# A change to a kernel

A Trainium2 kernel in Tile. Each change is traced through the code before it is run; then its result is given, and at the end why.

## The reference

~~~python
import numpy as np
import jax
import jax.numpy as jnp
def _softmax(x, axis=-1):
    return jax.nn.softmax(x, axis=axis)
def _gelu(x):
    return jax.nn.gelu(x, approximate=True)
def _silu(x):
    return jax.nn.silu(x)
def _sigmoid(x):
    return jax.nn.sigmoid(x)
def _layernorm(x, axis=-1, eps=1e-05):
    m = jnp.mean(x, axis=axis, keepdims=True)
    v = jnp.var(x, axis=axis, keepdims=True)
    return (x - m) / jnp.sqrt(v + eps)
def _scatter_add(tgt, idx, src, axis=0):
    return tgt.at[idx].add(src)
def _segment_sum(src, seg, n):
    return jax.ops.segment_sum(src, seg, n)
kernel_name = 'mk_flamingo_gated_d1_seqx_r2_f318de'
def setup_inputs(seed: int=0):
    np.random.seed(seed)
    _w = jnp.asarray
    def _rec_inputs():
        import jax
        import jax.numpy as jnp
        _rk = jax.random.key(seed)
        x = -0.000125 + 0.9999 * jax.random.normal(jax.random.fold_in(_rk, 1), (8, 512, 2048), jnp.float32)
        _lenS = 512 - jax.random.randint(jax.random.fold_in(_rk, 7), (8,), 0, max(1, 512 // 4) + 1, jnp.int32)
        _lenS2 = 512 - jax.random.randint(jax.random.fold_in(_rk, 8), (8,), 0, max(1, 512 // 4) + 1, jnp.int32)
        _ctx_4096P = jax.random.normal(jax.random.fold_in(_rk, 11), (8, 16, 2048), jnp.float32)
        _ctx_4096c = jax.random.dirichlet(jax.random.fold_in(_rk, 511), 0.3 * jnp.ones((16,), jnp.float32), (8, 512))
        _ctx_4096t = jnp.einsum('bsk,bkd->bsd', _ctx_4096c, _ctx_4096P)
        _ctx_4096t = _ctx_4096t * jax.lax.rsqrt(jnp.mean(jnp.square(_ctx_4096t)) + 1e-12) * 0.953939
        ctx_4096 = -1.52775e-05 + 0.999936 * (_ctx_4096t + 0.3 * jax.random.normal(jax.random.fold_in(_rk, 611), (8, 512, 2048), jnp.float32))
        _validS = jnp.arange(512)[None, :] < _lenS[:, None]
        _validS2 = jnp.arange(512)[None, :] < _lenS2[:, None]
        _causal = jnp.tril(jnp.ones((512, 512), dtype=bool))
        mask_Bx1x4096_ff1 = jnp.where(jnp.ones((8, 1, 2048), dtype=bool), 1.0, 0.0).astype(jnp.float32)
        _g = jax.random.normal(jax.random.fold_in(_rk, 9001), (2, 1), jnp.float32)
        _g = jnp.sign(_g) * jnp.maximum(jnp.abs(_g), 1.0) + (_g == 0) * 1.0
        g_xattn = _g[0]
        g_ffn = _g[1]
        return (x, ctx_4096, mask_Bx1x4096_ff1, g_xattn, g_ffn)
    x, ctx_4096, mask_Bx1x4096_ff1, g_xattn, g_ffn = _rec_inputs()
    def _L0_xattn_setup():
        import jax, jax.numpy as jnp
        import numpy as np
        W = 128
        H = 8
        D = 512
        DK = D // 2
        def _to_patches(x):
            b, d, s = x.shape
            np_ = s // W
            return x.reshape(b, d, np_, W).transpose(0, 2, 1, 3).reshape(b * np_, d, W)
        key = jax.random.key(seed)
        ks = jax.random.split(key, 10)
        B, S = (8, 2048)
        qk = jax.random.normal(ks[0], (B, D, S), dtype=jnp.float32)
        v = jax.random.normal(ks[1], (B, D, S), dtype=jnp.float32)
        masks = jnp.ones((B, 1, S), dtype=jnp.float32)
        sc = 1.0 / np.sqrt(D)
        Wq = jax.random.normal(ks[2], (DK, D), dtype=jnp.float32) * sc
        bq = jnp.zeros((DK,), dtype=jnp.float32)
        Wk = jax.random.normal(ks[3], (DK, D), dtype=jnp.float32) * sc
        bk = jnp.zeros((DK,), dtype=jnp.float32)
        Wv = jax.random.normal(ks[4], (DK, D), dtype=jnp.float32) * sc
        bv = jnp.zeros((DK,), dtype=jnp.float32)
        Wo = jax.random.normal(ks[5], (D, DK), dtype=jnp.float32) * (1.0 / np.sqrt(DK))
        bo = jnp.zeros((D,), dtype=jnp.float32)
        return dict(qk=qk, v=v, masks=masks, Wq=Wq, bq=bq, Wk=Wk, bk=bk, Wv=Wv, bv=bv, Wo=Wo, bo=bo)
    _L0_xattn_all = _L0_xattn_setup()
    _L0_xattn_in = {k: v for k, v in _L0_xattn_all.items() if k in ('Wq', 'bq', 'Wk', 'bk', 'Wv', 'bv', 'Wo', 'bo')}
    del _L0_xattn_all
    def _L0_ffn_setup():
        import jax, jax.numpy as jnp
        import numpy as np
        K_TOP = 8
        key = jax.random.key(seed)
        k1, k2, k3 = jax.random.split(key, 3)
        B, S, H, E = (4, 2048, 2048, 64)
        hidden_states = jax.random.normal(k1, (B, S, H), dtype=jnp.float32)
        router_weight = jax.random.normal(k2, (E, H), dtype=jnp.float32)
        router_bias = jnp.zeros((E,), dtype=jnp.float32)
        expert_bias = jax.random.normal(k3, (E, H), dtype=jnp.float32) * 0.1
        return {'hidden_states': hidden_states, 'router_weight': router_weight, 'router_bias': router_bias, 'expert_bias': expert_bias}
    _L0_ffn_all = _L0_ffn_setup()
    _L0_ffn_in = {k: v for k, v in _L0_ffn_all.items() if k in ('router_weight', 'router_bias', 'expert_bias')}
    del _L0_ffn_all
    return {'x': x, 'ctx_4096': ctx_4096, 'mask_Bx1x4096_ff1': mask_Bx1x4096_ff1, 'g_xattn': g_xattn, 'g_ffn': g_ffn, 'L0_xattn_Wq': _L0_xattn_in['Wq'], 'L0_xattn_bq': _L0_xattn_in['bq'], 'L0_xattn_Wk': _L0_xattn_in['Wk'], 'L0_xattn_bk': _L0_xattn_in['bk'], 'L0_xattn_Wv': _L0_xattn_in['Wv'], 'L0_xattn_bv': _L0_xattn_in['bv'], 'L0_xattn_Wo': _L0_xattn_in['Wo'], 'L0_xattn_bo': _L0_xattn_in['bo'], 'L0_ffn_router_weight': _L0_ffn_in['router_weight'], 'L0_ffn_router_bias': _L0_ffn_in['router_bias'], 'L0_ffn_expert_bias': _L0_ffn_in['expert_bias']}
def reference(x, ctx_4096, mask_Bx1x4096_ff1, g_xattn, g_ffn, L0_xattn_Wq, L0_xattn_bq, L0_xattn_Wk, L0_xattn_bk, L0_xattn_Wv, L0_xattn_bv, L0_xattn_Wo, L0_xattn_bo, L0_ffn_router_weight, L0_ffn_router_bias, L0_ffn_expert_bias):
    import jax
    import jax.numpy as jnp
    def _L0_xattn_ref(qk, v, masks, Wq, bq, Wk, bk, Wv, bv, Wo, bo):
        import jax, jax.numpy as jnp
        import numpy as np
        W = 128
        H = 8
        D = 512
        DK = D // 2
        def _to_patches(x):
            b, d, s = x.shape
            np_ = s // W
            return x.reshape(b, d, np_, W).transpose(0, 2, 1, 3).reshape(b * np_, d, W)
        B, _, S = qk.shape
        np_ = S // W
        qp = _to_patches(qk)
        vp = _to_patches(v)
        mp = _to_patches(masks)
        q = jnp.einsum('ed,bdw->bew', Wq, qp) + bq[:, None]
        k = jnp.einsum('ed,bdw->bew', Wk, qp) + bk[:, None]
        val = jnp.einsum('ed,bdw->bew', Wv, vp) + bv[:, None]
        BN = q.shape[0]
        dh = DK // H
        qh = q.reshape(BN, H, dh, W)
        kh = k.reshape(BN, H, dh, W)
        vh = val.reshape(BN, H, dh, W)
        scores = jnp.einsum('bhdi,bhdj->bhij', qh, kh) / jnp.sqrt(jnp.asarray(dh, qh.dtype))
        scores = jnp.where(mp[:, :, None, :] > 0, scores, jnp.asarray(-1000000000.0, scores.dtype))
        attn = jax.nn.softmax(scores, axis=-1)
        o = jnp.einsum('bhij,bhdj->bhdi', attn, vh).reshape(BN, DK, W)
        o = jax.nn.gelu(o, approximate=False)
        out = jnp.einsum('de,bew->bdw', Wo, o) + bo[:, None]
        out = out.reshape(B, np_, D, W).transpose(0, 2, 1, 3).reshape(B, D, S)
        out = out * masks
        return out
    def _L0_ffn_ref(hidden_states, router_weight, router_bias, expert_bias):
        import jax, jax.numpy as jnp
        import numpy as np
        K_TOP = 8
        B, S, H = hidden_states.shape
        E = router_weight.shape[0]
        T = B * S
        flat = hidden_states.reshape(T, H)
        logits = jnp.einsum('th,eh->te', flat, router_weight) + router_bias
        scores = jax.nn.softmax(logits, axis=-1)
        topk_w, topk_idx = jax.lax.top_k(scores, K_TOP)
        w_sum = topk_w.sum(axis=-1, keepdims=True)
        w_dense = jnp.zeros((T, E), dtype=scores.dtype).at[jnp.arange(T)[:, None], topk_idx].add(topk_w)
        bias_mix = jnp.einsum('te,eh->th', w_dense, expert_bias)
        out = flat * w_sum + bias_mix
        return out.reshape(B, S, H)
    x = x + jnp.tanh(g_xattn[0]) * _L0_xattn_ref(_layernorm(x, axis=-1), ctx_4096, mask_Bx1x4096_ff1, L0_xattn_Wq, L0_xattn_bq, L0_xattn_Wk, L0_xattn_bk, L0_xattn_Wv, L0_xattn_bv, L0_xattn_Wo, L0_xattn_bo)
    x = x + jnp.tanh(g_ffn[0]) * _L0_ffn_ref(_layernorm(x, axis=-1), L0_ffn_router_weight, L0_ffn_router_bias, L0_ffn_expert_bias)
    return x
~~~

## The kernel

This version passes the check below.

~~~python
import math
from contextlib import ExitStack
import concourse.bass as bass
import concourse.tile as tile
from concourse import mybir
from concourse.masks import make_identity
from concourse._compat import with_exitstack
F32 = mybir.dt.float32
BF16 = mybir.dt.bfloat16
AF = mybir.ActivationFunctionType
ALU = mybir.AluOpType
AX = mybir.AxisListType
PSUM = bass.MemoryType.PSUM
P = 128
EPS = 1e-5
NEG = -1e9
def bf16_terms(value, n):
    import ml_dtypes
    terms = []
    for _ in range(n):
        t = float(ml_dtypes.bfloat16(value))
        terms.append(t)
        value -= t
    assert value == 0.0
    return terms
@with_exitstack
def flamingo_gated_kernel(
    ctx: ExitStack,
    tc: tile.TileContext,
    x: bass.AP,
    c: bass.AP,
    masks: bass.AP,
    g_xattn: bass.AP,
    g_ffn: bass.AP,
    wqT: bass.AP,
    bq: bass.AP,
    wkT: bass.AP,
    bk: bass.AP,
    wvT: bass.AP,
    bv: bass.AP,
    woT: bass.AP,
    bo: bass.AP,
    rwT: bass.AP,
    rb: bass.AP,
    eb: bass.AP,
    out: bass.AP,
):
    nc = tc.nc
    B, D, S = x.shape
    DK = wqT.shape[1]
    E = eb.shape[0]
    H = 8
    DH = DK // H
    W = P
    NM = D // P
    NE = DK // P
    HR = P // DH
    CW = 512
    NCH = S // CW
    NPC = CW // W
    NHALF = 2
    PH = NPC // NHALF
    HW = PH * W
    NST = S // 512
    NK = S // P
    scale = 1.0 / math.sqrt(DH)
    const = ctx.enter_context(tc.tile_pool(name="const", bufs=1))
    xpool = ctx.enter_context(tc.tile_pool(name="xpool", bufs=6))
    p2 = ctx.enter_context(tc.tile_pool(name="p2", bufs=2))
    small = ctx.enter_context(tc.tile_pool(name="small", bufs=3))
    ps_sc = ctx.enter_context(tc.tile_pool(name="ps_sc", bufs=2, space=PSUM))
    ps_tr = ctx.enter_context(tc.tile_pool(name="ps_tr", bufs=2, space=PSUM))
    ps_mm = ctx.enter_context(tc.tile_pool(name="ps_mm", bufs=3, space=PSUM))
    ps_av = ctx.enter_context(tc.tile_pool(name="ps_av", bufs=1, space=PSUM))
    def load_x(b):
        tiles = []
        for m in range(NM):
            xt = xpool.tile([P, S], F32, tag="x", name=f"x_{b}_{m}")
            nc.sync.dma_start(xt, x[b, m * P : (m + 1) * P, :])
            tiles.append(xt)
        return tiles
    xs_next = load_x(0)
    wq_sb = const.tile([P, NM, DK], F32, name="wq_sb")
    wk_sb = const.tile([P, NM, DK], F32, name="wk_sb")
    wv_sb = const.tile([P, NM, DK], F32, name="wv_sb")
    for t, src in ((wq_sb, wqT), (wk_sb, wkT), (wv_sb, wvT)):
        nc.scalar.dma_start(t, src.rearrange("(m p) e -> p m e", p=P))
    wo_sb = const.tile([P, NE, D], F32, name="wo_sb")
    nc.scalar.dma_start(wo_sb, woT.rearrange("(t p) d -> p t d", p=P))
    rw_sb = const.tile([P, NK, E], F32, name="rw_sb")
    nc.scalar.dma_start(rw_sb, rwT.rearrange("(k p) e -> p k e", p=P))
    eb_sb = const.tile([E, S], F32, name="eb_sb")
    nc.scalar.dma_start(eb_sb, eb)
    bq_sb = const.tile([P, NE], F32, name="bq_sb")
    bk_sb = const.tile([P, NE], F32, name="bk_sb")
    bo_sb = const.tile([P, NM], F32, name="bo_sb")
    with nc.allow_non_contiguous_dma(reason="short bias vectors onto partitions"):
        nc.scalar.dma_start(bq_sb, bq.rearrange("(t p) -> p t", p=P))
        nc.scalar.dma_start(bk_sb, bk.rearrange("(t p) -> p t", p=P))
        nc.scalar.dma_start(bo_sb, bo.rearrange("(t p) -> p t", p=P))
    bv_sb = const.tile([P, DK], F32, name="bv_sb")
    nc.scalar.dma_start(bv_sb, bv.partition_broadcast(P))
    rb_sb = const.tile([P, E], F32, name="rb_sb")
    nc.scalar.dma_start(rb_sb, rb.partition_broadcast(P))
    gates = const.tile([P, 2], F32, name="gates")
    nc.scalar.dma_start(gates[:, 0:1], g_xattn.partition_broadcast(P))
    nc.scalar.dma_start(gates[:, 1:2], g_ffn.partition_broadcast(P))
    tgates = const.tile([P, 2], F32, name="tgates")
    nc.scalar.activation(tgates, gates, AF.Tanh)
    bqs_sb = const.tile([P, NE], F32, name="bqs_sb")
    nc.vector.tensor_scalar_mul(bqs_sb, bq_sb, scale)
    ident = const.tile([P, P], F32, name="ident")
    make_identity(nc, ident)
    eps_sb = const.tile([P, 1], F32, name="eps_sb")
    nc.vector.memset(eps_sb, EPS)
    negw = const.tile([P, P], BF16, name="negw")
    nc.vector.memset(negw, 0.0)
    for i, t in enumerate(bf16_terms(NEG, 3)):
        nc.vector.memset(negw[32 * i : 32 * i + 1, :], t)
    kblk = []
    for hf in range(NHALF):
        kb = const.tile([P, NE, PH, HR, W], F32, name=f"kblk{hf}")
        nc.gpsimd.memset(kb, 0.0)
        kblk.append(kb)
    def rstd_of(mv, name):
        r = small.tile([P, NM], F32, tag="rstd", name=name)
        nc.scalar.activation(r, mv[:, :, 1], AF.Sqrt, bias=eps_sb)
        nc.vector.reciprocal(r, r)
        return r
    for b in range(B):
        xs = xs_next
        mv1 = small.tile([P, NM, 2], F32, tag="mv1", name=f"mv1_{b}")
        for m in range(NM):
            st = small.tile([P, NST, 6], F32, tag="st1", name=f"st1_{b}_{m}")
            for i in range(NST):
                nc.vector.bn_stats(st[:, i, :], xs[m][:, i * 512 : (i + 1) * 512])
            nc.vector.bn_aggr(mv1[:, m, :], st)
        rs1 = rstd_of(mv1, f"rs1_{b}")
        st2 = [
            small.tile([P, NCH, 6], F32, tag=f"st2_{m}", name=f"st2_{b}_{m}", bufs=2)
            for m in range(NM)
        ]
        for ch in range(NCH):
            cs = slice(ch * CW, (ch + 1) * CW)
            n = f"{b}_{ch}"
            cx = p2.tile([P, NM, CW], F32, tag="cx", name=f"cx_{n}")
            nc.sync.dma_start(cx, c[b, :, cs].rearrange("(m p) s -> p m s", p=P))
            mk = p2.tile([P, CW], F32, tag="mk", name=f"mk_{n}")
            nc.sync.dma_start(mk, masks[b, :, cs].to_broadcast([P, CW]))
            m01 = p2.tile([P, CW], F32, tag="m01", name=f"m01_{n}")
            nc.vector.tensor_scalar(m01, mk, 0.0, None, ALU.is_gt)
            mneg = p2.tile([P, CW], BF16, tag="mneg", name=f"mneg_{n}")
            nc.vector.tensor_scalar(mneg, m01, -1.0, 1.0, ALU.mult, ALU.add)
            xn = p2.tile([P, NM, CW], F32, tag="xn", name=f"xn_{n}")
            for m in range(NM):
                nc.vector.tensor_scalar(
                    xn[:, m, :], xs[m][:, cs], mv1[:, m, 0:1], rs1[:, m : m + 1],
                    ALU.subtract, ALU.mult,
                )
            qs = p2.tile([P, NE, CW], F32, tag="qs", name=f"qs_{n}")
            for t in range(NE):
                ts = slice(t * P, (t + 1) * P)
                pq = ps_mm.tile([P, CW], F32, tag="mm", name=f"pq_{n}_{t}")
                for m in range(NM):
                    nc.tensor.matmul(
                        pq, wq_sb[:, m, ts], xn[:, m, :], start=(m == 0), stop=(m == NM - 1)
                    )
                nc.scalar.activation(
                    qs[:, t, :], pq, AF.Identity, bias=bqs_sb[:, t : t + 1], scale=scale
                )
                pk = ps_mm.tile([P, CW], F32, tag="mm", name=f"pk_{n}_{t}")
                for m in range(NM):
                    nc.tensor.matmul(
                        pk, wk_sb[:, m, ts], xn[:, m, :], start=(m == 0), stop=(m == NM - 1)
                    )
                for hf in range(NHALF):
                    hs = slice(hf * HW, (hf + 1) * HW)
                    for r in range(HR):
                        rows = slice(r * DH, (r + 1) * DH)
                        nc.vector.scalar_tensor_tensor(
                            kblk[hf][rows, t, :, r, :],
                            pk[rows, hs].rearrange("p (a w) -> p a w", w=W),
                            bk_sb[rows, t : t + 1],
                            m01[rows, hs].rearrange("p (a w) -> p a w", w=W),
                            ALU.add,
                            ALU.mult,
                        )
            vT = p2.tile([P, NPC, DK], F32, tag="vT", name=f"vT_{n}")
            for hp in range(NPC // 2):
                pv = ps_mm.tile([P, 2, DK], F32, tag="mm", name=f"pv_{n}_{hp}")
                for i in range(2):
                    a = 2 * hp + i
                    for m in range(NM):
                        nc.tensor.matmul(
                            pv[:, i, :], cx[:, m, a * W : (a + 1) * W], wv_sb[:, m, :],
                            start=(m == 0), stop=(m == NM - 1),
                        )
                nc.vector.tensor_tensor(
                    vT[:, 2 * hp : 2 * hp + 2, :], pv,
                    bv_sb[:, None, :].to_broadcast([P, 2, DK]), ALU.add,
                )
            o = p2.tile([P, NE, CW], F32, tag="o", name=f"o_{n}")
            for a in range(NPC):
                hf, ah = a // PH, a % PH
                ws = slice(a * W, (a + 1) * W)
                at = p2.tile([P, H, W], F32, tag="at", name=f"at_{n}_{a}")
                nmx = small.tile([P, H], F32, tag="nmx", name=f"nmx_{n}_{a}")
                rsum = small.tile([P, H], F32, tag="rsum", name=f"rsum_{n}_{a}")
                for t in range(NE):
                    sc = ps_sc.tile([P, HR, W], F32, tag="sc", name=f"sc_{n}_{a}_{t}")
                    nc.tensor.matmul(
                        sc, negw, mneg[:, None, ws].to_broadcast([P, HR, W]),
                        start=True, stop=False,
                    )
                    nc.tensor.matmul(
                        sc, qs[:, t, ws], kblk[hf][:, t, ah, :, :], start=False, stop=True
                    )
                    nc.vector.tensor_reduce(
                        nmx[:, t * HR : (t + 1) * HR], sc, AX.X, ALU.max, negate=True
                    )
                    for r in range(HR):
                        h = t * HR + r
                        nc.scalar.activation(
                            at[:, h, :], sc[:, r, :], AF.Exp,
                            bias=nmx[:, h : h + 1], accum_out=rsum[:, h : h + 1],
                        )
                nc.vector.reciprocal(rsum, rsum)
                nc.gpsimd.tensor_tensor(
                    at, at, rsum[:, :, None].to_broadcast([P, H, W]), ALU.mult
                )
                atT = p2.tile([P, H, W], F32, tag="atT", name=f"atT_{n}_{a}")
                for t in range(NE):
                    pt = ps_tr.tile([P, HR, W], F32, tag="tr", name=f"pt_{n}_{a}_{t}")
                    for r in range(HR):
                        nc.tensor.transpose(pt[:, r, :], at[:, t * HR + r, :], ident)
                    nc.scalar.copy(atT[:, t * HR : (t + 1) * HR, :], pt)
                pa = ps_av.tile([P, NE, W], F32, tag="av", name=f"pa_{n}_{a}")
                for t in range(NE):
                    for r in range(HR):
                        h = t * HR + r
                        nc.tensor.matmul(
                            pa[r * DH : (r + 1) * DH, t, :],
                            vT[:, a, h * DH : (h + 1) * DH],
                            atT[:, h, :],
                            start=True,
                            stop=True,
                        )
                nc.vector.tensor_copy(o[:, :, ws], pa)
            nc.scalar.activation(o, o, AF.Gelu)
            for m in range(NM):
                po = ps_mm.tile([P, CW], F32, tag="mm", name=f"po_{n}_{m}")
                for t in range(NE):
                    nc.tensor.matmul(
                        po, wo_sb[:, t, m * P : (m + 1) * P], o[:, t, :],
                        start=(t == 0), stop=(t == NE - 1),
                    )
                tmp = p2.tile([P, CW], F32, tag="tmp", name=f"tmp_{n}_{m}")
                nc.vector.scalar_tensor_tensor(
                    tmp, po, bo_sb[:, m : m + 1], mk, ALU.add, ALU.mult
                )
                nc.vector.scalar_tensor_tensor(
                    xs[m][:, cs], tmp, tgates[:, 0:1], xs[m][:, cs], ALU.mult, ALU.add
                )
                nc.vector.bn_stats(st2[m][:, ch, :], xs[m][:, cs])
        if b + 1 < B:
            xs_next = load_x(b + 1)
        mv2 = small.tile([P, NM, 2], F32, tag="mv2", name=f"mv2_{b}")
        for m in range(NM):
            nc.vector.bn_aggr(mv2[:, m, :], st2[m])
        rs2 = rstd_of(mv2, f"rs2_{b}")
        for m in range(NM):
            n = f"{b}_{m}"
            x2 = p2.tile([P, S], F32, tag="x2", name=f"x2_{n}")
            nc.vector.tensor_scalar(
                x2, xs[m], mv2[:, m, 0:1], rs2[:, m : m + 1], ALU.subtract, ALU.mult
            )
            pl = ps_mm.tile([P, E], F32, tag="mm", name=f"pl_{n}")
            for k4 in range(NK // 4):
                px = ps_tr.tile([P, 4, P], F32, tag="tr", name=f"px_{n}_{k4}")
                for i in range(4):
                    k = 4 * k4 + i
                    nc.tensor.transpose(px[:, i, :], x2[:, k * P : (k + 1) * P], ident)
                x2T = p2.tile([P, 4, P], F32, tag="x2T", name=f"x2T_{n}_{k4}", bufs=3)
                nc.scalar.copy(x2T, px)
                for i in range(4):
                    k = 4 * k4 + i
                    nc.tensor.matmul(
                        pl, x2T[:, i, :], rw_sb[:, k, :], start=(k == 0), stop=(k == NK - 1)
                    )
            lg = small.tile([P, E], F32, tag="lg", name=f"lg_{n}")
            nc.vector.tensor_tensor(lg, pl, rb_sb, ALU.add)
            nm = small.tile([P, 1], F32, tag="nm", name=f"nm_{n}")
            nc.vector.tensor_reduce(nm, lg, AX.X, ALU.max, negate=True)
            es = small.tile([P, 1], F32, tag="es", name=f"es_{n}")
            nc.scalar.activation(lg, lg, AF.Exp, bias=nm, accum_out=es)
            nc.vector.reciprocal(es, es)
            nc.vector.tensor_scalar_mul(lg, lg, es)
            top = small.tile([P, 8], F32, tag="top", name=f"top_{n}")
            nc.vector.max(top, lg)
            rest = small.tile([P, E], F32, tag="rest", name=f"rest_{n}")
            nc.vector.match_replace(rest, top, lg, 0.0)
            nc.vector.tensor_tensor(rest, lg, rest, ALU.subtract)
            wsum = small.tile([P, 1], F32, tag="wsum", name=f"wsum_{n}")
            nc.vector.tensor_reduce(wsum, top, AX.X, ALU.add)
            pw = ps_tr.tile([E, P], F32, tag="tr", name=f"pw_{n}")
            nc.tensor.transpose(pw, rest, ident)
            wT = small.tile([E, P], F32, tag="wT", name=f"wT_{n}")
            nc.scalar.copy(wT, pw)
            for j in range(S // 512):
                js = slice(j * 512, (j + 1) * 512)
                pb = ps_mm.tile([P, 512], F32, tag="mm", name=f"pb_{n}_{j}")
                nc.tensor.matmul(pb, wT, eb_sb[:, js], start=True, stop=True)
                nc.vector.scalar_tensor_tensor(
                    x2[:, js], x2[:, js], wsum, pb, ALU.mult, ALU.add
                )
            nc.vector.scalar_tensor_tensor(
                xs[m], x2, tgates[:, 1:2], xs[m], ALU.mult, ALU.add
            )
            nc.sync.dma_start(out[b, m * P : (m + 1) * P, :], xs[m])
_TRANSPOSED = ["L0_xattn_Wq", "L0_xattn_Wk", "L0_xattn_Wv", "L0_xattn_Wo", "L0_ffn_router_weight"]
_INS = [
    "x", "ctx_4096", "mask_Bx1x4096_ff1", "g_xattn", "g_ffn",
    "L0_xattn_Wq", "L0_xattn_bq", "L0_xattn_Wk", "L0_xattn_bk", "L0_xattn_Wv", "L0_xattn_bv",
    "L0_xattn_Wo", "L0_xattn_bo",
    "L0_ffn_router_weight", "L0_ffn_router_bias", "L0_ffn_expert_bias",
]
_OUT = ((8, 512, 2048), "float32")
def kernel(**inputs):
    import numpy as np
    import concourse.bacc as bacc
    from concourse.bass_utils import run_bass_kernel_spmd
    nc = bacc.Bacc("TRN2", target_bir_lowering=False, num_devices=1)
    arrays, args = {}, []
    for name in _INS:
        a = np.asarray(inputs[name])
        a = np.ascontiguousarray(a.T if name in _TRANSPOSED else a)
        arrays[f"in_{name}"] = a
        args.append(
            nc.dram_tensor(f"in_{name}", a.shape, mybir.dt.from_np(a.dtype), kind="ExternalInput").ap()
        )
    shape, dtype = _OUT
    res = nc.dram_tensor(
        "out_dram", shape, mybir.dt.from_np(np.dtype(dtype)), kind="ExternalOutput"
    ).ap()
    with tile.TileContext(nc) as tc:
        flamingo_gated_kernel(tc, *args, res)
    r = run_bass_kernel_spmd(nc, [arrays], core_ids=[0])
    return r.results[0]["out_dram"]
~~~

## The check

Each version is built for the chip and then run in the instruction-level simulator with its race detector on. The run must end, and the outputs must be finite and agree with the reference within bounds. A version can fail by a data race, a semaphore race, a deadlock, NaN or inf, wrong values, a read of memory that it has not written, or a refusal by the build. The simulator fills memory that was never written with NaN and refuses most reads of bytes that still belong to an earlier tile. Tile gives a tile its slot at its first write; tiles of one tag take their slots in the order in which the code first writes them, while other ready work may be reordered; a deadlock over slots is found when the kernel is built.

## Change 1, to the kernel above

~~~diff
--- before.py
+++ after.py
@@ -65,21 +65,20 @@
     NK = S // P
     scale = 1.0 / math.sqrt(DH)
     const = ctx.enter_context(tc.tile_pool(name="const", bufs=1))
-    xpool = ctx.enter_context(tc.tile_pool(name="xpool", bufs=6))
+    xpool = ctx.enter_context(tc.tile_pool(name="xpool", bufs=8))
     p2 = ctx.enter_context(tc.tile_pool(name="p2", bufs=2))
     small = ctx.enter_context(tc.tile_pool(name="small", bufs=3))
     ps_sc = ctx.enter_context(tc.tile_pool(name="ps_sc", bufs=2, space=PSUM))
     ps_tr = ctx.enter_context(tc.tile_pool(name="ps_tr", bufs=2, space=PSUM))
     ps_mm = ctx.enter_context(tc.tile_pool(name="ps_mm", bufs=3, space=PSUM))
     ps_av = ctx.enter_context(tc.tile_pool(name="ps_av", bufs=1, space=PSUM))
-    def load_x(b):
-        tiles = []
-        for m in range(NM):
-            xt = xpool.tile([P, S], F32, tag="x", name=f"x_{b}_{m}")
-            nc.sync.dma_start(xt, x[b, m * P : (m + 1) * P, :])
-            tiles.append(xt)
-        return tiles
-    xs_next = load_x(0)
+    xs = {}
+    def load_x(b, m):
+        xt = xpool.tile([P, S], F32, tag="x", name=f"x_{b}_{m}")
+        nc.sync.dma_start(xt, x[b, m * P : (m + 1) * P, :])
+        xs[b, m] = xt
+    for m in range(NM):
+        load_x(0, m)
     wq_sb = const.tile([P, NM, DK], F32, name="wq_sb")
     wk_sb = const.tile([P, NM, DK], F32, name="wk_sb")
     wv_sb = const.tile([P, NM, DK], F32, name="wv_sb")
@@ -111,8 +110,6 @@
     nc.vector.tensor_scalar_mul(bqs_sb, bq_sb, scale)
     ident = const.tile([P, P], F32, name="ident")
     make_identity(nc, ident)
-    eps_sb = const.tile([P, 1], F32, name="eps_sb")
-    nc.vector.memset(eps_sb, EPS)
     negw = const.tile([P, P], BF16, name="negw")
     nc.vector.memset(negw, 0.0)
     for i, t in enumerate(bf16_terms(NEG, 3)):
@@ -123,172 +120,199 @@
         nc.gpsimd.memset(kb, 0.0)
         kblk.append(kb)
     def rstd_of(mv, name):
+        v = small.tile([P, NM], F32, tag="var", name=f"v{name}")
+        nc.vector.tensor_scalar(v, mv[:, :, 1], EPS, None, ALU.add)
         r = small.tile([P, NM], F32, tag="rstd", name=name)
-        nc.scalar.activation(r, mv[:, :, 1], AF.Sqrt, bias=eps_sb)
+        nc.scalar.activation(r, v, AF.Sqrt)
         nc.vector.reciprocal(r, r)
+        y = small.tile([P, NM], F32, tag="newton", name=f"y{name}")
+        nc.vector.tensor_tensor(y, r, r, ALU.mult)
+        nc.vector.tensor_tensor(y, y, v, ALU.mult)
+        nc.vector.tensor_scalar(y, y, -0.5, 1.5, ALU.mult, ALU.add)
+        nc.vector.tensor_tensor(r, r, y, ALU.mult)
         return r
-    for b in range(B):
-        xs = xs_next
-        mv1 = small.tile([P, NM, 2], F32, tag="mv1", name=f"mv1_{b}")
+    ln1, ln2 = {}, {}
+    def stats_x(b):
+        mv = small.tile([P, NM, 2], F32, tag="mv1", name=f"mv1_{b}")
         for m in range(NM):
             st = small.tile([P, NST, 6], F32, tag="st1", name=f"st1_{b}_{m}")
             for i in range(NST):
-                nc.vector.bn_stats(st[:, i, :], xs[m][:, i * 512 : (i + 1) * 512])
-            nc.vector.bn_aggr(mv1[:, m, :], st)
-        rs1 = rstd_of(mv1, f"rs1_{b}")
-        st2 = [
+                nc.vector.bn_stats(st[:, i, :], xs[b, m][:, i * 512 : (i + 1) * 512])
+            nc.vector.bn_aggr(mv[:, m, :], st)
+        ln1[b] = mv, rstd_of(mv, f"rs1_{b}")
+        ln2[b] = [
             small.tile([P, NCH, 6], F32, tag=f"st2_{m}", name=f"st2_{b}_{m}", bufs=2)
             for m in range(NM)
         ]
-        for ch in range(NCH):
-            cs = slice(ch * CW, (ch + 1) * CW)
-            n = f"{b}_{ch}"
-            cx = p2.tile([P, NM, CW], F32, tag="cx", name=f"cx_{n}")
-            nc.sync.dma_start(cx, c[b, :, cs].rearrange("(m p) s -> p m s", p=P))
-            mk = p2.tile([P, CW], F32, tag="mk", name=f"mk_{n}")
-            nc.sync.dma_start(mk, masks[b, :, cs].to_broadcast([P, CW]))
-            m01 = p2.tile([P, CW], F32, tag="m01", name=f"m01_{n}")
-            nc.vector.tensor_scalar(m01, mk, 0.0, None, ALU.is_gt)
+    loaded, made = {}, {}
+    def load_chunk(b, ch):
+        cs = slice(ch * CW, (ch + 1) * CW)
+        cx = p2.tile([P, NM, CW], F32, tag="cx", name=f"cx_{b}_{ch}")
+        nc.sync.dma_start(cx, c[b, :, cs].rearrange("(m p) s -> p m s", p=P))
+        mk = p2.tile([P, CW], F32, tag="mk", name=f"mk_{b}_{ch}")
+        nc.sync.dma_start(mk, masks[b, :, cs].to_broadcast([P, CW]))
+        loaded[b, ch] = cx, mk
+    def project_steps(b, ch):
+        cs = slice(ch * CW, (ch + 1) * CW)
+        n = f"{b}_{ch}"
+        cx, mk = loaded.pop((b, ch))
+        t = {}
+        def norm():
+            t["m01"] = p2.tile([P, CW], F32, tag="m01", name=f"m01_{n}")
+            nc.vector.tensor_scalar(t["m01"], mk, 0.0, None, ALU.is_gt)
             mneg = p2.tile([P, CW], BF16, tag="mneg", name=f"mneg_{n}")
-            nc.vector.tensor_scalar(mneg, m01, -1.0, 1.0, ALU.mult, ALU.add)
-            xn = p2.tile([P, NM, CW], F32, tag="xn", name=f"xn_{n}")
+            nc.vector.tensor_scalar(mneg, t["m01"], -1.0, 1.0, ALU.mult, ALU.add)
+            mv, rs = ln1[b]
+            t["xn"] = p2.tile([P, NM, CW], F32, tag="xn", name=f"xn_{n}", bufs=1)
             for m in range(NM):
                 nc.vector.tensor_scalar(
-                    xn[:, m, :], xs[m][:, cs], mv1[:, m, 0:1], rs1[:, m : m + 1],
+                    t["xn"][:, m, :], xs[b, m][:, cs], mv[:, m, 0:1], rs[:, m : m + 1],
                     ALU.subtract, ALU.mult,
                 )
+            vT = p2.tile([P, NPC, DK], F32, tag="vT", name=f"vT_{n}")
             qs = p2.tile([P, NE, CW], F32, tag="qs", name=f"qs_{n}")
-            for t in range(NE):
-                ts = slice(t * P, (t + 1) * P)
-                pq = ps_mm.tile([P, CW], F32, tag="mm", name=f"pq_{n}_{t}")
+            o = p2.tile([P, NE, CW], F32, tag="o", name=f"o_{n}")
+            t["vT"], t["qs"] = vT, qs
+            made[b, ch] = mk, mneg, qs, vT, o
+        def values(hp):
+            pv = ps_mm.tile([P, 2, DK], F32, tag="mm", name=f"pv_{n}_{hp}")
+            for i in range(2):
+                a = 2 * hp + i
                 for m in range(NM):
                     nc.tensor.matmul(
-                        pq, wq_sb[:, m, ts], xn[:, m, :], start=(m == 0), stop=(m == NM - 1)
+                        pv[:, i, :], cx[:, m, a * W : (a + 1) * W], wv_sb[:, m, :],
+                        start=(m == 0), stop=(m == NM - 1),
                     )
+            nc.vector.tensor_tensor(
+                t["vT"][:, 2 * hp : 2 * hp + 2, :], pv,
+                bv_sb[:, None, :].to_broadcast([P, 2, DK]), ALU.add,
+            )
+        def project(w, e, name):
+            pp = ps_mm.tile([P, CW], F32, tag="mm", name=f"{name}_{n}_{e}")
+            for m in range(NM):
+                nc.tensor.matmul(
+                    pp, w[:, m, e * P : (e + 1) * P], t["xn"][:, m, :],
+                    start=(m == 0), stop=(m == NM - 1),
+                )
+            return pp
+        def queries(e):
+            nc.scalar.activation(
+                t["qs"][:, e, :], project(wq_sb, e, "pq"), AF.Identity,
+                bias=bqs_sb[:, e : e + 1], scale=scale,
+            )
+        def keys(e):
+            pk = project(wk_sb, e, "pk")
+            for hf in range(NHALF):
+                hs = slice(hf * HW, (hf + 1) * HW)
+                for r in range(HR):
+                    rows = slice(r * DH, (r + 1) * DH)
+                    nc.vector.scalar_tensor_tensor(
+                        kblk[hf][rows, e, :, r, :],
+                        pk[rows, hs].rearrange("p (a w) -> p a w", w=W),
+                        bk_sb[rows, e : e + 1],
+                        t["m01"][rows, hs].rearrange("p (a w) -> p a w", w=W),
+                        ALU.add,
+                        ALU.mult,
+                    )
+        return [
+            lambda: (norm(), values(0)),
+            lambda: (values(1), queries(0)),
+            lambda: (queries(1), keys(0)),
+            lambda: keys(1),
+        ]
+    def softmax(b, ch, a):
+        _, mneg, qs, _, _ = made[b, ch]
+        n = f"{b}_{ch}_{a}"
+        ws = slice(a * W, (a + 1) * W)
+        at = p2.tile([P, H, W], F32, tag="at", name=f"at_{n}")
+        nmx = small.tile([P, H], F32, tag="nmx", name=f"nmx_{n}")
+        rsum = small.tile([P, H], F32, tag="rsum", name=f"rsum_{n}")
+        for e in range(NE):
+            sc = ps_sc.tile([P, HR, W], F32, tag="sc", name=f"sc_{n}_{e}")
+            nc.tensor.matmul(
+                sc, negw, mneg[:, None, ws].to_broadcast([P, HR, W]), start=True, stop=False
+            )
+            nc.tensor.matmul(
+                sc, qs[:, e, ws], kblk[a // PH][:, e, a % PH, :, :], start=False, stop=True
+            )
+            nc.vector.tensor_reduce(
+                nmx[:, e * HR : (e + 1) * HR], sc, AX.X, ALU.max, negate=True
+            )
+            for r in range(HR):
+                h = e * HR + r
                 nc.scalar.activation(
-                    qs[:, t, :], pq, AF.Identity, bias=bqs_sb[:, t : t + 1], scale=scale
-                )
-                pk = ps_mm.tile([P, CW], F32, tag="mm", name=f"pk_{n}_{t}")
-                for m in range(NM):
-                    nc.tensor.matmul(
-                        pk, wk_sb[:, m, ts], xn[:, m, :], start=(m == 0), stop=(m == NM - 1)
-                    )
-                for hf in range(NHALF):
-                    hs = slice(hf * HW, (hf + 1) * HW)
-                    for r in range(HR):
-                        rows = slice(r * DH, (r + 1) * DH)
-                        nc.vector.scalar_tensor_tensor(
-                            kblk[hf][rows, t, :, r, :],
-                            pk[rows, hs].rearrange("p (a w) -> p a w", w=W),
-                            bk_sb[rows, t : t + 1],
-                            m01[rows, hs].rearrange("p (a w) -> p a w", w=W),
-                            ALU.add,
-                            ALU.mult,
-                        )
-            vT = p2.tile([P, NPC, DK], F32, tag="vT", name=f"vT_{n}")
-            for hp in range(NPC // 2):
-                pv = ps_mm.tile([P, 2, DK], F32, tag="mm", name=f"pv_{n}_{hp}")
-                for i in range(2):
-                    a = 2 * hp + i
-                    for m in range(NM):
-                        nc.tensor.matmul(
-                            pv[:, i, :], cx[:, m, a * W : (a + 1) * W], wv_sb[:, m, :],
-                            start=(m == 0), stop=(m == NM - 1),
-                        )
-                nc.vector.tensor_tensor(
-                    vT[:, 2 * hp : 2 * hp + 2, :], pv,
-                    bv_sb[:, None, :].to_broadcast([P, 2, DK]), ALU.add,
-                )
-            o = p2.tile([P, NE, CW], F32, tag="o", name=f"o_{n}")
-            for a in range(NPC):
-                hf, ah = a // PH, a % PH
-                ws = slice(a * W, (a + 1) * W)
-                at = p2.tile([P, H, W], F32, tag="at", name=f"at_{n}_{a}")
-                nmx = small.tile([P, H], F32, tag="nmx", name=f"nmx_{n}_{a}")
-                rsum = small.tile([P, H], F32, tag="rsum", name=f"rsum_{n}_{a}")
-                for t in range(NE):
-                    sc = ps_sc.tile([P, HR, W], F32, tag="sc", name=f"sc_{n}_{a}_{t}")
-                    nc.tensor.matmul(
-                        sc, negw, mneg[:, None, ws].to_broadcast([P, HR, W]),
-                        start=True, stop=False,
-                    )
-                    nc.tensor.matmul(
-                        sc, qs[:, t, ws], kblk[hf][:, t, ah, :, :], start=False, stop=True
-                    )
-                    nc.vector.tensor_reduce(
-                        nmx[:, t * HR : (t + 1) * HR], sc, AX.X, ALU.max, negate=True
-                    )
-                    for r in range(HR):
-                        h = t * HR + r
-                        nc.scalar.activation(
-                            at[:, h, :], sc[:, r, :], AF.Exp,
-                            bias=nmx[:, h : h + 1], accum_out=rsum[:, h : h + 1],
-                        )
-                nc.vector.reciprocal(rsum, rsum)
-                nc.gpsimd.tensor_tensor(
-                    at, at, rsum[:, :, None].to_broadcast([P, H, W]), ALU.mult
-                )
-                atT = p2.tile([P, H, W], F32, tag="atT", name=f"atT_{n}_{a}")
-                for t in range(NE):
-                    pt = ps_tr.tile([P, HR, W], F32, tag="tr", name=f"pt_{n}_{a}_{t}")
-                    for r in range(HR):
-                        nc.tensor.transpose(pt[:, r, :], at[:, t * HR + r, :], ident)
-                    nc.scalar.copy(atT[:, t * HR : (t + 1) * HR, :], pt)
-                pa = ps_av.tile([P, NE, W], F32, tag="av", name=f"pa_{n}_{a}")
-                for t in range(NE):
-                    for r in range(HR):
-                        h = t * HR + r
-                        nc.tensor.matmul(
-                            pa[r * DH : (r + 1) * DH, t, :],
-                            vT[:, a, h * DH : (h + 1) * DH],
-                            atT[:, h, :],
-                            start=True,
-                            stop=True,
-                        )
-                nc.vector.tensor_copy(o[:, :, ws], pa)
-            nc.scalar.activation(o, o, AF.Gelu)
+                    at[:, h, :], sc[:, r, :], AF.Exp,
+                    bias=nmx[:, h : h + 1], accum_out=rsum[:, h : h + 1],
+                )
+        nc.vector.reciprocal(rsum, rsum)
+        nc.gpsimd.tensor_tensor(at, at, rsum[:, :, None].to_broadcast([P, H, W]), ALU.mult)
+        return at
+    def weigh(b, ch, a, at):
+        _, _, _, vT, o = made[b, ch]
+        n = f"{b}_{ch}_{a}"
+        atT = p2.tile([P, H, W], F32, tag="atT", name=f"atT_{n}")
+        for e in range(NE):
+            pt = ps_tr.tile([P, HR, W], F32, tag="tr", name=f"pt_{n}_{e}")
+            for r in range(HR):
+                nc.tensor.transpose(pt[:, r, :], at[:, e * HR + r, :], ident)
+            nc.scalar.copy(atT[:, e * HR : (e + 1) * HR, :], pt)
+        pa = ps_av.tile([P, NE, W], F32, tag="av", name=f"pa_{n}")
+        for h in range(H):
+            e, r = h // HR, h % HR
+            nc.tensor.matmul(
+                pa[r * DH : (r + 1) * DH, e, :], vT[:, a, h * DH : (h + 1) * DH], atT[:, h, :],
+                start=True, stop=True,
+            )
+        nc.vector.tensor_copy(o[:, :, a * W : (a + 1) * W], pa)
+    def attended(b, ch):
+        cs = slice(ch * CW, (ch + 1) * CW)
+        n = f"{b}_{ch}"
+        mk, _, _, _, o = made.pop((b, ch))
+        nc.scalar.activation(o, o, AF.Gelu)
+        for m in range(NM):
+            po = ps_mm.tile([P, CW], F32, tag="mm", name=f"po_{n}_{m}")
+            for e in range(NE):
+                nc.tensor.matmul(
+                    po, wo_sb[:, e, m * P : (m + 1) * P], o[:, e, :],
+                    start=(e == 0), stop=(e == NE - 1),
+                )
+            tmp = p2.tile([P, CW], F32, tag="tmp", name=f"tmp_{n}_{m}")
+            nc.vector.scalar_tensor_tensor(tmp, po, bo_sb[:, m : m + 1], mk, ALU.add, ALU.mult)
+            xc = xs[b, m][:, cs]
+            nc.vector.scalar_tensor_tensor(xc, tmp, tgates[:, 0:1], xc, ALU.mult, ALU.add)
+            nc.vector.bn_stats(ln2[b][m][:, ch, :], xc)
+    def expert_steps(b):
+        t = {}
+        NG = 4
+        def start():
+            mv = small.tile([P, NM, 2], F32, tag="mv2", name=f"mv2_{b}")
             for m in range(NM):
-                po = ps_mm.tile([P, CW], F32, tag="mm", name=f"po_{n}_{m}")
-                for t in range(NE):
-                    nc.tensor.matmul(
-                        po, wo_sb[:, t, m * P : (m + 1) * P], o[:, t, :],
-                        start=(t == 0), stop=(t == NE - 1),
-                    )
-                tmp = p2.tile([P, CW], F32, tag="tmp", name=f"tmp_{n}_{m}")
-                nc.vector.scalar_tensor_tensor(
-                    tmp, po, bo_sb[:, m : m + 1], mk, ALU.add, ALU.mult
-                )
-                nc.vector.scalar_tensor_tensor(
-                    xs[m][:, cs], tmp, tgates[:, 0:1], xs[m][:, cs], ALU.mult, ALU.add
-                )
-                nc.vector.bn_stats(st2[m][:, ch, :], xs[m][:, cs])
-        if b + 1 < B:
-            xs_next = load_x(b + 1)
-        mv2 = small.tile([P, NM, 2], F32, tag="mv2", name=f"mv2_{b}")
-        for m in range(NM):
-            nc.vector.bn_aggr(mv2[:, m, :], st2[m])
-        rs2 = rstd_of(mv2, f"rs2_{b}")
-        for m in range(NM):
+                nc.vector.bn_aggr(mv[:, m, :], ln2[b][m])
+            t["ln"] = mv, rstd_of(mv, f"rs2_{b}")
+        def route(m, g):
             n = f"{b}_{m}"
-            x2 = p2.tile([P, S], F32, tag="x2", name=f"x2_{n}")
-            nc.vector.tensor_scalar(
-                x2, xs[m], mv2[:, m, 0:1], rs2[:, m : m + 1], ALU.subtract, ALU.mult
-            )
-            pl = ps_mm.tile([P, E], F32, tag="mm", name=f"pl_{n}")
-            for k4 in range(NK // 4):
-                px = ps_tr.tile([P, 4, P], F32, tag="tr", name=f"px_{n}_{k4}")
-                for i in range(4):
-                    k = 4 * k4 + i
-                    nc.tensor.transpose(px[:, i, :], x2[:, k * P : (k + 1) * P], ident)
-                x2T = p2.tile([P, 4, P], F32, tag="x2T", name=f"x2T_{n}_{k4}", bufs=3)
-                nc.scalar.copy(x2T, px)
-                for i in range(4):
-                    k = 4 * k4 + i
-                    nc.tensor.matmul(
-                        pl, x2T[:, i, :], rw_sb[:, k, :], start=(k == 0), stop=(k == NK - 1)
-                    )
-            lg = small.tile([P, E], F32, tag="lg", name=f"lg_{n}")
-            nc.vector.tensor_tensor(lg, pl, rb_sb, ALU.add)
+            if g == 0:
+                mv, rs = t["ln"]
+                t["x2"] = p2.tile([P, S], F32, tag="x2", name=f"x2_{n}", bufs=1)
+                nc.vector.tensor_scalar(
+                    t["x2"], xs[b, m], mv[:, m, 0:1], rs[:, m : m + 1], ALU.subtract, ALU.mult
+                )
+                t["lg"] = small.tile([P, E], F32, tag="lg", name=f"lg_{n}")
+            px = ps_tr.tile([P, NG, P], F32, tag="tr", name=f"px_{n}_{g}")
+            for i in range(NG):
+                k = NG * g + i
+                nc.tensor.transpose(px[:, i, :], t["x2"][:, k * P : (k + 1) * P], ident)
+            x2T = p2.tile([P, NG, P], F32, tag="x2T", name=f"x2T_{n}_{g}")
+            nc.scalar.copy(x2T, px)
+            pl = ps_mm.tile([P, E], F32, tag="mm", name=f"pl_{n}_{g}")
+            for i in range(NG):
+                nc.tensor.matmul(
+                    pl, x2T[:, i, :], rw_sb[:, NG * g + i, :], start=(i == 0), stop=(i == NG - 1)
+                )
+            nc.vector.tensor_tensor(t["lg"], pl, rb_sb if g == 0 else t["lg"], ALU.add)
+        def mix(m):
+            n = f"{b}_{m}"
+            lg, x2 = t["lg"], t["x2"]
             nm = small.tile([P, 1], F32, tag="nm", name=f"nm_{n}")
             nc.vector.tensor_reduce(nm, lg, AX.X, ALU.max, negate=True)
             es = small.tile([P, 1], F32, tag="es", name=f"es_{n}")
@@ -313,10 +337,52 @@
                 nc.vector.scalar_tensor_tensor(
                     x2[:, js], x2[:, js], wsum, pb, ALU.mult, ALU.add
                 )
-            nc.vector.scalar_tensor_tensor(
-                xs[m], x2, tgates[:, 1:2], xs[m], ALU.mult, ALU.add
-            )
-            nc.sync.dma_start(out[b, m * P : (m + 1) * P, :], xs[m])
+            xt = xs.pop((b, m))
+            nc.vector.scalar_tensor_tensor(xt, x2, tgates[:, 1:2], xt, ALU.mult, ALU.add)
+            nc.sync.dma_start(out[b, m * P : (m + 1) * P, :], xt)
+            if b + 2 < B:
+                load_x(b + 2, m)
+        steps = [start]
+        for m in range(NM):
+            steps += [lambda m=m, g=g: route(m, g) for g in range(NK // NG)]
+            steps.append(lambda m=m: mix(m))
+        return steps
+    chunks = [(b, ch) for b in range(B) for ch in range(NCH)]
+    load_chunk(*chunks[0])
+    load_chunk(*chunks[1])
+    stats_x(0)
+    for m in range(NM):
+        load_x(1, m)
+    for step in project_steps(*chunks[0]):
+        step()
+    before, experts = None, []
+    def finish(patch):
+        weigh(*patch)
+        b, ch, a, _ = patch
+        if a == NPC - 1:
+            attended(b, ch)
+            if ch == NCH - 1:
+                experts.extend(expert_steps(b))
+    for i, (b, ch) in enumerate(chunks):
+        if i + 2 < len(chunks):
+            load_chunk(*chunks[i + 2])
+        steps = []
+        for a in range(NPC):
+            at = softmax(b, ch, a)
+            if a == 0 and i + 1 < len(chunks):
+                steps = project_steps(*chunks[i + 1])
+                if chunks[i + 1][1] == 0:
+                    stats_x(chunks[i + 1][0])
+            if steps:
+                steps.pop(0)()
+            for _ in range(min(2, len(experts))):
+                experts.pop(0)()
+            if before is not None:
+                finish(before)
+            before = (b, ch, a, at)
+    finish(before)
+    for step in experts:
+        step()
 _TRANSPOSED = ["L0_xattn_Wq", "L0_xattn_Wk", "L0_xattn_Wv", "L0_xattn_Wo", "L0_ffn_router_weight"]
 _INS = [
     "x", "ctx_4096", "mask_Bx1x4096_ff1", "g_xattn", "g_ffn",
~~~

### Trace

1. The hunks in order.
 - `xpool` goes from 6 to 8 slots of 8 KiB. `load_x(b, m)` loads one tile and files it in the dict `xs`.
 - `eps_sb` goes. `rstd_of` gains the tags `var` and `newton` and a Newton step.
 - `stats_x` fills `ln1` and `ln2`. `load_chunk` loads `cx` and `mk` two chunks ahead.
 - `project_steps` cuts a chunk's projection into four steps. `xn` has one buffer, and `kblk` is still one pair of const tiles.
 - `softmax`, `weigh` and `attended` are split, with `weigh` one patch late.
 - `expert_steps` cuts the second layer into 21 steps. `x2` has one buffer, and `pl` is one tile per group, summed into `lg`.
 - A driver loop over 32 chunks interleaves all of it.

2. Does it fit in SBUF?
 - Const tiles: weights 28672, bias columns 3×32, `bv_sb` 1024, `rb_sb` 256, the gates pair and `bqs_sb` 96, `ident` 512, `negw` 256, `kblk` 16384. That gives 47296.
 - `xpool`: 8×8192 = 65536.
 - `p2` in KiB: cx 16, mk 4, m01 4, mneg 2, xn 8, qs 8, vT 8, o 8, at 8, atT 8, tmp 4, x2 8, x2T 4. That is 90 KiB, or 92160 bytes.
 - `small`: 1472×3 plus 768 for the `st2` tags, or 5184.
 - Total 210176 against the about 208 KiB that the Trainium skill's SBUF page leaves usable. It fits. PSUM is 2+2+3+1 = 8 banks, as many as exist.

3. Are the `rstd_of` operands legal and written? `v` is written by `tensor_scalar(v, mv[:, :, 1], EPS, ...)` before `Sqrt` and the Newton lines read it. `y = 1.5 - 0.5*r*r*v` refines r. All tiles are in SBUF. Closed by code order.

4. Does each x tile exist before its reads?
 - The prologue loads b = 0 and 1, which fills 8 slots. `mix(m)` of b ends with the output DMA and then `load_x(b + 2, m)`, so slot order matches.
 - Experts of b are added at the end of patch (b+1, ch 0, a 0). At two steps per patch the 21 steps run from a=1 of ch 0 to a=3 of ch 2.
 - `stats_x(b+2)` is called at ch 3, a=0, after all four loads. It also precedes `steps.pop(0)()`, so `ln1` is set before `norm` reads it.

5. Can slots wait in a ring?
 - At chunk i, `load_chunk(i+2)` writes `mk_{i+2}`, whose slot belongs to `mk_i`, read last by `attended(i)` in chunk i+1 at a=0. Suppose the sync queue then holds later x loads and outputs. Does `attended(i)` need any of them? It needs `o`, its own x tiles (loaded long before) and `mm` banks freed by compute. No ring.
 - `vT_{i+1}` is first written at chunk i, a=0, in `values(0)`, while `weigh(i-1, 3)`, the last reader of that slot, comes later in the same trip. The pending add holds one of three `mm` banks. The two expert steps between can use the other two, whose readers are ready vector work, and `weigh` needs no `mm` bank. Ready work may pass the add, so this also ends.

6. Do `qs`, `mneg` and `xn` survive? `qs_{i+1}` takes the slot of `qs_{i-1}`, whose softmaxes are all earlier. `xn_{i+1}` needs `keys(1)` of chunk i, done at a=3 of chunk i-1. `o_{i+1}` is first written after `attended(i-1)`. Closed.

7. Does `kblk` survive? It has no per-chunk buffer.
 - The writer is `kblk[hf][rows, e, :, r, :]`, run for hf = 0 and 1. So `keys(e)` overwrites all four patches of its e.
 - The reader is `kblk[a // PH][:, e, a % PH, :, :]` in `softmax(b, ch, a)`.
 - The step list is norm+values(0), values(1)+queries(0), queries(1)+keys(0), keys(1).

8. By hand for chunk 0 (i=0), with `steps` for chunk 1:
 - a=0: `softmax(0)` reads `kblk[0][:, :, 0]`; then norm and values(0).
 - a=1: `softmax(1)` reads `kblk[0][:, :, 1]`; then values(1) and queries(0).
 - a=2: `softmax(2)` reads `kblk[1][:, :, 0]`; then queries(1), and `keys(0)` of chunk 1 writes the key blocks of `kblk[0][:, 0]` and `kblk[1][:, 0]`, for both patches of each.
 - a=3: `softmax(3)` reads `kblk[1][:, 0, 1]` for e=0, already overwritten with chunk 1's keys. For e=1 it reads `kblk[1][:, 1, 1]`, still chunk 0's, since `keys(1)` follows it.

 So patch 3 pairs chunk 0's queries with chunk 1's keys in heads 0 to 3. A middle trip, i=15, does the same across the batch boundary. Only i=31 escapes, since it builds no steps.

9. Would this show as a race? Tile tracks the write-then-read on the same const tile in program order and inserts the wait. The accesses are ordered, only in the wrong order. The bytes are written and finite, so no NaN arises either.

10. Is the error large enough? It affects 31 of 32 patch-3 windows, half the heads. Scores have spread near 1, so the attention weights are unrelated to the right ones. The attention output shifts by several hundredths against x near 1. The router then multiplies rows by unit-variance weights over 2048 columns, so logits move by about 1 and near ties can flip. The bound is not printed, so a loose one could conceivably hide this.

11. Weighing: space, slot order and x lifetimes close. `keys(0)` one patch early in step 8 is certain on every schedule. The forecast is finite output with wrong values in the last 128 columns of nearly every 512-column chunk.

Verdict before the run: it gives wrong values (chance of passing: 5 in 100).

### Result

The version gave wrong values.

~~~text
output 0 (8, 512, 2048): relative error 1.058e-01 (under 2e-2 is asked for); farthest at (5, 137, 332): 0.2448137104511261 for -0.14560766518115997
~~~

## Trying a fix

Steps 7 and 8 found the early `keys(0)`. The 1.058e-01 follows; column 332 is in patch 2, but layer two's statistics and routing span row 137, so errors spread. A second `kblk` pair (16384 bytes) overflows step 2's space, so both writes must follow `softmax(3)`.

~~~diff
--- before.py
+++ after.py
@@ -218,6 +218,6 @@
             lambda: (norm(), values(0)),
             lambda: (values(1), queries(0)),
-            lambda: (queries(1), keys(0)),
-            lambda: keys(1),
+            lambda: queries(1),
+            lambda: (keys(0), keys(1)),
         ]
     def softmax(b, ch, a):
~~~

Both key writes now follow `softmax(3)` in code and precede the next chunk's `softmax(0)`, so every score reads its own chunk's keys. `xn` and `m01` are still live at a=3, and no space is added. The two `pk` tiles wait only on scores whose `at` slot an earlier `weigh` frees, so no ring is expected. The remaining risk is a second numeric fault behind the first; none shows in the code. Chance of passing: 93 in 100.

The patched version passed the check.

The pass confirms that program order was the whole fault the check could see; the patched version was not run on a chip. It cures the fault, giving up `keys(0)` between softmaxes 2 and 3. "both writes must follow `softmax(3)`" holds for `keys` as it is written, since each call fills all four patches; writes split by patch would need this only for `kblk[1][:, :, 1]`, and could refill `kblk[0]` after `softmax(1)`. "wait only on scores" is false: each `pk` also needs an `mm` bank.

## Why change 1 failed

The rule comes from the code. `kblk` is one pair of const tiles with no copy per chunk, so a part may be rewritten only after the last softmax that reads it. Before change 1 each chunk wrote all the key blocks of `kblk` ahead of its own four patches, and the next chunk's writes came after them in program order. A chip would read the same wrong keys, since the order is the program's own; this was not run.

The trace in hindsight. Steps 7 and 8 decided it, and step 9 rightly separates this from a race.

Step 11 is too narrow: "wrong values in the last 128 columns of nearly every 512-column chunk". The farthest element lies in patch 2, whose own keys were intact; its error likely came through the second layer, whose normalisation and router sum over the whole row, as step 10 itself noted of the router.

Step 10's "several hundredths" and "about 1" were guesses, and the result settles its doubt about a loose bound. The trace names no second fault, and the patched version's pass shows none.

To carry over. When work for the next chunk is interleaved with work on the current one, list for each single-copy tile which slices each step overwrites and check that the last read of each such slice's old contents comes earlier in program order; ordering added by Tile does not repair the wrong order.
